# A change to a kernel

A Trainium2 kernel in raw Bass. Each change is traced through the code before it is run; then its result is given, and at the end why.

## The kernel

This version passes the check below. Parts that the changes do not touch are left out, as marked.

~~~python
import concourse.bass as bass
from concourse import mybir
from contextlib import ExitStack
def adaln_ffn_kernel(nc: bass.Bass, x, cond, fside, w0, b0, w1, b1, w2, b2, mixw, mixb, ffa, ffb, ffr,
                     convw, ctxw, wmain, lora_a, lora_b, gw1, gb1, gamma, beta, gw2, gb2, out):
    fp32 = mybir.dt.float32
    fp32r = mybir.dt.float32r
    ALU = mybir.AluOpType
    ACT = mybir.ActivationFunctionType
    AXX = mybir.AxisListType.X
    P = 128
    NB, C, H = x.shape
    K0 = mixw.shape[0]
    E0, R0 = ffa.shape[0], ffa.shape[1]
    ER0 = E0 * R0
    UC = ER0 + E0
    SCALE0 = 16.0 / float(R0) ** 0.5
    E1, R1 = lora_a.shape[0], lora_a.shape[2]
    ER1 = E1 * R1
    G1 = gw1.shape[0]
    GC = G1 + ER1
    TAPS = convw.shape[2]
    CG = convw.shape[1]
    CAPACITY = int(3.0 * NB * C / E1)
    ALPHA = 1.0 / R1
    EPS = 1e-05
    BT = P // C
    NT = 4
    NS = NB // (BT * NT)
    Q = 4
    M = H // Q
    HC = H // P
    SH = 3
    ST = NT * H
    x_v = x.rearrange("(s t b) c h -> s (b c) t h", t=NT, b=BT)
    out_v = out.rearrange("(n b) c h -> n (b c) h", b=BT)
    ctx = ExitStack()
    with ctx:
        def sb(name, shape, dt=fp32):
            return ctx.enter_context(nc.sbuf_tensor(name, shape, dt))
        def sem(name):
            return ctx.enter_context(nc.semaphore(name))
        def row(v, axis, n):
            v = v.unsqueeze(axis)
            shape = list(v.shape)
            shape[axis] = n
            return v.broadcast_to(shape)
        def wait(eng, s, value):
            if not isinstance(value, int) or value > 0:
                eng.wait_ge(s, value)
# ... lines 51 to 56 left out
        xs = [sb(f"xs{i}", [P, NT, H]) for i in range(2)]
# ... lines 58 to 65 left out
        pm = sb("pm", [P, HC, UC])
        rs = sb("rs", [P, UC])
        b_hi = sb("b_hi", [P, H], fp32r)
        b_lo = sb("b_lo", [P, H], fp32r)
        ga = sb("ga", [P, Q, GC])
# ... lines 71 to 73 left out
        gw2bd = sb("gw2bd", [P, NT, E1])
        ident = sb("ident", [P, P])
        ones = sb("ones", [P, P])
# ... lines 77 to 107 left out
        def early(parts, shape):
            n = 1
            for d in shape:
                n *= d
            a = y_all[0:parts, at[0]:at[0] + n]
            at[0] += n
            assert at[0] <= NS * ST
            if len(shape) == 1:
                return a
            names = "abcd"[:len(shape)]
            return a.rearrange(f"p ({' '.join(names)}) -> p {' '.join(names)}",
                               **{k: d for k, d in zip(names[1:], shape[1:])})
        wn = early(P, [HC, H])
        wk = early(K0, [C, C])
# ... lines 122 to 125 left out
        gw1n = early(G1, [H])
        gw2n = early(E1, [NT, G1])
# ... lines 128 to 131 left out
        condT = early(P, [P])
# ... lines 133 to 139 left out
        ctxn = early(C, [P])
        ctxT = early(P, [C])
        ctxb = early(P, [C])
        fsb = early(P, [C])
# ... lines 144 to 151 left out
        def pb(name):
            return ctx.enter_context(nc.psum_tensor(name, [P, 512], fp32))
        ps_a = [pb("ps_a0"), pb("ps_a1")]
        ps_t = pb("ps_t")
        ps_v = pb("ps_v")
        ps_d = [pb("ps_d0"), pb("ps_d1")]
        ps_c = pb("ps_c")
        ps_g = pb("ps_g")
        cbias = nc.dram_tensor("cbias", (NB * C,), fp32).ap()
        s_x = [sem(f"x_loaded{i}") for i in range(2)]
        s_bias = [sem(f"bias_loaded{i}") for i in range(2)]
        s_ld = {n: sem(f"ld_{n}") for n in ("cond", "w0", "w1", "w2", "b0", "b1", "b2", "side", "aw", "mixw", "mixb", "bn", "w", "gate", "ctx", "conv",
                                            "lora", "lora_a", "rows")}
# ... lines 165 to 167 left out
        s_zero = sem("zeros_ready")
        names = ("condT", "pm", "h1", "ctxT", "b", "h2", "gw1", "att", "ctx", "rs", "attT", "mix0", "mix1")
        s_sp = {n: sem(f"setup_ps_{n}") for n in names}
        s_ss = {n: sem(f"setup_sb_{n}") for n in names}
        s_wps, s_whi, s_wlo = sem("w_ps"), sem("w_hi"), sem("w_lo")
        s_mps, s_msa, s_msd = sem("mix_ps"), sem("mix_copied_act"), sem("mix_copied_dve")
        s_mbps, s_mbsb = sem("mixbias_ps"), sem("mixbias_sb")
# ... lines 175 to 177 left out
        s_attd, s_atte = sem("att_shifted"), sem("att_exp")
        s_xtp, s_xt = sem("xT_ps"), sem("xT_copied")
        s_up, s_u = sem("u_ps"), sem("u_copied")
        s_bd, s_vb = sem("mixbd_ready"), sem("vbias_ready")
        s_vp, s_v = sem("v_ps"), sem("v_ready")
        s_df0, s_ex0 = sem("gate0_shifted"), sem("gate0_exp")
        s_c0 = sem("gate0_chain")
        s_gm, s_gtp, s_gt = sem("gm_ready"), sem("gmT_ps"), sem("gmT_copied")
# ... lines 186 to 201 left out
        s_lp, s_yo = sem("lora_ps"), [sem(f"out_ready{i}") for i in range(NT)]
        s_out = [sem(f"out_stored{i}") for i in range(NT)]
        ltw = [xs[0][:, i, :] for i in range(2)]
        lt = [xs[1][:, i, :] for i in range(2)]
        lt_hi = [wt_hi[:, i, :] for i in range(2)]
        lt_lo = [wt_lo[:, i, :] for i in range(2)]
        yo = [xT[:, t, :, :].rearrange("p c m -> p (c m)") for t in range(NT)]
        ps_l = [ps_d[0], ps_d[1], ps_c, ps_g]
        MG = C // 4
        ps_m = [ps_c, ps_g, ps_d[0], ps_d[1]]
        def chain(eng, s, base):
            n = [0]
            def link(ins):
                n[0] += 1
                ins.then_inc(s, 1)
                eng.wait_ge(s, base + n[0])
            return link, n
        N_C0, N_C1, N_C2 = 13, 9, 14
        def steps(eng, step, first, last):
            for s in range(first, 2):
                step(s, s % 2, s // 2)
            with eng.Fori(1, NS // 2 - 1) as k:
                step(k * 2, 0, k)
                step(k * 2 + 1, 1, k)
            for s in range(NS - 2, last + 1):
                step(s, s % 2, s // 2)
        def has(s, ahead):
            return not isinstance(s, int) or 0 <= s + ahead < NS
        def upto(count, most):
            return min(count, most) if isinstance(count, int) else count
        block = ctx.enter_context(nc.Block())
        @block.sync
        def _(sp):
            sp.dma_start(condn, cond).then_inc(s_ld["cond"], 16)
            sp.dma_start(w0n, w0).then_inc(s_ld["w0"], 16)
            sp.dma_start(w1n, w1).then_inc(s_ld["w1"], 16)
            sp.dma_start(w2n, w2).then_inc(s_ld["w2"], 16)
            sp.dma_start(xs[0][:, :, :], x_v[0]).then_inc(s_x[0], 16)
            sp.dma_start(ctxn, ctxw).then_inc(s_ld["ctx"], 16)
            sp.dma_start(wk, mixw.rearrange("k o i a -> k o (i a)")).then_inc(s_ld["mixw"], 16)
            sp.dma_start(mbn, row(mixb, 1, BT)).then_inc(s_ld["mixb"], 16)
            for e in range(E0):
                sp.dma_start(bn[:, :, e * R0:(e + 1) * R0],
                             ffb[e].rearrange("(c p) r -> p c r", p=P)).then_inc(s_ld["bn"], 16)
            for g in range(C // CG):
                sp.dma_start(cwt[g * CG:(g + 1) * CG, :, :],
                             convw[g * CG:(g + 1) * CG].rearrange("o i k -> i o k")).then_inc(s_ld["conv"], 16)
            sp.dma_start(gw1n, gw1).then_inc(s_ld["gate"], 16)
            sp.dma_start(gw2n, row(gw2, 1, NT)).then_inc(s_ld["gate"], 16)
            sp.dma_start(xs[1][:, :, :], x_v[1]).then_inc(s_x[1], 16)
            sp.dma_start(lbn, lora_b.rearrange("e r h -> (e r) h")).then_inc(s_ld["lora"], 16)
            sp.dma_start(wn, wmain.rearrange("(c p) h -> p c h", p=P)).then_inc(s_ld["w"], 16)
            for e in range(E1):
                sp.dma_start(ga[:, :, G1 + e * R1:G1 + (e + 1) * R1],
                             lora_a[e].rearrange("(m q) r -> m q r", q=Q)).then_inc(s_ld["lora_a"], 16)
            wait(sp, s_cbias, 16)
            sp.dma_start(bias[0][:, :, :, :].rearrange("p t b c -> p (t b c)"),
                         cbias[0:NT * P].partition_broadcast(P)).then_inc(s_bias[0], 16)
            def step(s, par, k):
                if has(s, 0) and has(s, 2):
                    wait(sp, s_x1, s * NT + NT)
                    sp.dma_start(xs[par][:, :, :],
                                 x_v[bass.ds(s + 2, 1)].rearrange("s p t h -> p (s t) h")).then_inc(s_x[par], 16)
                if has(s, 0) and has(s, 1):
                    wait(sp, s_o1, s * NT)
                    sp.dma_start(bias[1 - par][:, :, :, :].rearrange("p t b c -> p (t b c)"),
                                 cbias[bass.ds((s + 1) * (NT * P), NT * P)].partition_broadcast(P))\
                      .then_inc(s_bias[1 - par], 16)
            steps(sp, step, -1, NS - 1)
            with sp.Fori(0, NS) as s:
                for t in range(NT):
                    sp.wait_ge(s_yo[t], s + 1)
                    sp.dma_start(out_v[bass.ds(s * NT + t, 1)].rearrange("n p h -> p (n h)"), yo[t])\
                      .then_inc(s_out[t], 16)
            for t in range(NT):
                sp.wait_ge(s_out[t], 16 * NS)
        @block.gpsimd
        def _(pool):
            pool.memset(ident[:, :], 0.0).then_inc(s_id, 1)
            pool.memset(ones[:, :], 1.0).then_inc(s_id, 1)
            pool.memset(repmask[:, :], 1.0).then_inc(s_id, 1)
            pool.memset(gq, 1.0).then_inc(s_id, 1)
            pool.memset(upper[:, :, :], 1.0).then_inc(s_id, 1)
            pool.wait_ge(s_id, 5)
            pool.affine_select(out=ident[:, :], in_=ident[:, :], compare_op=ALU.not_equal, fill=1.0, base=0,
                               pattern=[[-1, P]], channel_multiplier=1).then_inc(s_const, 1)
            pool.affine_select(out=repmask[:, :], in_=repmask[:, :], compare_op=ALU.is_ge, fill=0.0, base=0,
# ... lines 289 to 298 left out
            pool.dma_start(b2b, b2.partition_broadcast(P)).then_inc(s_ld["b2"], 16)
            pool.dma_start(fsb, fside.partition_broadcast(P)).then_inc(s_ld["side"], 16)
            for e in range(E0):
                pool.memset(sel0[:, e:e + 1], 2.0 - e)
# ... lines 303 to 306 left out
            pool.memset(cnt[:, :, :], 0.0).then_inc(s_const, 1)
            pool.memset(taps, 0.0).then_inc(s_zero, 1)
            for i in range(2):
                pool.memset(xp[i][:, :, :, 0:1], 0.0)
                pool.memset(xp[i][:, :, :, M + 1:M + 2], 0.0).then_inc(s_zero, 1)
            pool.memset(gw2bd[:, :, :], 0.0).then_inc(s_zero, 1)
            for d, src in ((gb1_b, gb1), (gamma_b, gamma), (beta_b, beta), (gb2_b, gb2)):
                pool.dma_start(d[:, :], src.partition_broadcast(P)).then_inc(s_ld["rows"], 16)
            def mixing(u):
                wait(pool, s_vp, u)
                pool.tensor_tensor(
                    mixbd[:, :, :, :],
                    mix_all[:, :, bass.ds(u * (NT * BT), NT * BT)].rearrange("p o (t r) -> p t r o", r=BT),
                    row(row(repmask[:, :], 1, NT), 3, C), ALU.mult).then_inc(s_bd, 1)
                wait(pool, s_v, u)
                pool.tensor_tensor(vb[:, :, :], row(mixbias[:, bass.ds(u * NT, NT)], 2, UC),
                                   row(rs[:, :], 1, NT), ALU.mult).then_inc(s_vb, 1)
            pool.wait_ge(s_ld["bn"], 16 * E0)
            pool.tensor_copy(bn2, row(bn, 2, 2)).then_inc(s_bn, 1)
            pool.wait_ge(s_const, 5)
            pool.wait_ge(s_msa, MG // 2)
            pool.wait_ge(s_msd, MG // 2)
            pool.wait_ge(s_mbsb, 1)
            pool.wait_ge(s_ss["rs"], 1)
            mixing(0)
            mixing(1)
            def step(s, par, k):
                if has(s, 2):
                    mixing(s + 2)
                if has(s, 0):
                    for t in range(NT):
                        pool.wait_ge(s_o1h, s * NT + t + 1)
                        pool.tensor_tensor(o1l[t % 2][:, :, :], o1[t % 2][:, :, :, :].rearrange("p q b c -> p q (b c)"),
                                           o1h[t % 2][:, :, :].bitcast(fp32), ALU.subtract).then_inc(s_o1l, 1)
                    pool.wait_ge(s_var, s + 1)
                    pool.tensor_tensor(small[:, 16, :], small[:, 15, :], mhalf[:, :], ALU.pow).then_inc(s_rstd, 1)
            steps(pool, step, 0, NS - 1)
            def weigh(u, buffer):
                pool.wait_ge(s_w, 2 if not isinstance(u, int) or u > 0 else 1)
                wait(pool, s_ltp, u - 1)
                pool.tensor_tensor(
                    ltw[buffer].rearrange("p (t e r) -> p t e r", t=NT, e=E1),
                    tmp_all[:, bass.ds(u * (NT * ER1), NT * ER1)].rearrange("p (t e r) -> p t e r", t=NT, e=E1),
                    row(wst_all[:, bass.ds(u * NT, NT), 0, :], 3, R1), ALU.mult).then_inc(s_lt, 1)
            weigh(0, 0)
            def split(s, par, k):
                if has(s, 2):
                    weigh(s + 2, par)
                if has(s, 1):
                    pool.wait_ge(s_lth, s + 2)
                    wait(pool, s_lp, s * NT)
                    pool.tensor_tensor(lt_lo[1 - par][:, :], lt[1 - par][:, :], lt_hi[1 - par][:, :].bitcast(fp32),
                                       ALU.subtract).then_inc(s_ltl, 1)
            steps(pool, split, -1, NS - 1)
        @block.scalar
        def _(act):
            act.dma_start(b0c, b0.rearrange("(p a) -> p a", a=1)).then_inc(s_ld["b0"], 16)
            act.dma_start(aw[0:ER0], ffa.rearrange("e r h -> (e r) h")).then_inc(s_ld["aw"], 16)
            act.dma_start(aw[ER0:UC], ffr).then_inc(s_ld["aw"], 16)
            act.dma_start(b1c, b1.rearrange("(p a) -> p a", a=1)).then_inc(s_ld["b1"], 16)
            def x_transposed(u, tiles=range(NT)):
                for t in tiles:
                    act.wait_ge(s_xtp, u * NT + t + 1)
                    if t == 0:
                        wait(act, s_up, u)
                    nc.scalar.activation(xT[:, t, :, :].rearrange("p c m -> p (c m)"), ps_a[t % 2][:, :],
                                         ACT.Copy).then_inc(s_xt, 1)
            def u_out(u):
                act.wait_ge(s_up, u + 1)
                wait(act, s_vp, u)
                nc.scalar.activation(u_sb[:, :, :].rearrange("p t c -> p (t c)"), ps_a[0][:, 0:NT * UC],
                                     ACT.Copy).then_inc(s_u, 1)
            def gate0_exp(u):
                act.wait_ge(s_df0, u + 1)
                nc.scalar.activation(sc0[:, 1, :, :], sc0[:, 0, :, :], ACT.Exp).then_inc(s_ex0, 1)
            act.wait_ge(s_sp["h1"], 1)
            act.wait_ge(s_ld["b0"], 16)
            nc.scalar.activation(h1, ps_t[:, 0:P], ACT.Gelu, bias=b0c).then_inc(s_ss["h1"], 1)
            act.wait_ge(s_sp["h2"], 1)
            act.wait_ge(s_ld["b1"], 16)
            nc.scalar.activation(h2, ps_t[:, 0:P], ACT.Gelu, bias=b1c).then_inc(s_ss["h2"], 1)
            act.wait_ge(s_attd, 1)
            nc.scalar.activation(atte, att, ACT.Exp).then_inc(s_atte, 1)
            x_transposed(0, (0, 1))
            act.wait_ge(s_sp["mix0"], 1)
            nc.scalar.activation(mixn[:, 0:C // 2, :, :],
                                 row(ps_d[0][:, :].rearrange("p (o i) -> p o i", i=C), 2, BT), ACT.Copy)\
              .then_inc(s_ss["mix0"], 1)
            x_transposed(0, (2, 3))
            for g in range(0, MG, 2):
                act.wait_ge(s_mps, g + 1)
                nc.scalar.activation(mix_all[:, 4 * g:4 * g + 4, :].rearrange("p o b -> p (o b)"),
                                     ps_m[g % 4][:, :], ACT.Copy).then_inc(s_msa, 1)
            u_out(0)
            act.wait_ge(s_ss["ctx"], 1)
            act.dma_start(cbias.rearrange("(b c) -> b c", c=C), ctxb).then_inc(s_cbias, 16)
            x_transposed(1, (0, 1))
            gate0_exp(0)
            x_transposed(1, (2, 3))
            u_out(1)
            def w_hi(q):
                act.wait_ge(s_wps, q + 1)
                nc.scalar.activation(wt_hi[:, q, :].rearrange("p (q m) -> p q m", q=Q),
                                     ps_d[q % 2][:, :].rearrange("p (m q) -> p q m", q=Q),
                                     ACT.Copy).then_inc(s_whi, 1)
            def step(s, par, k):
                def o_hi(t):
                    act.wait_ge(s_o1, s * NT + t + 1)
                    wait(act, s_mp, s * NT + max(t - 1, 0))
                    nc.scalar.activation(o1h[t % 2][:, :, :], o1[t % 2][:, :, :, :].rearrange("p q b c -> p q (b c)"),
                                         ACT.Copy).then_inc(s_o1h, 1)
                def ga_out(t):
                    act.wait_ge(s_gp, s * NT + t + 1)
                    if t == 0:
                        wait(act, s_h, s)
                    nc.scalar.activation(hs[:, t, :], ps_g[:, 0:G1], ACT.Copy)
                    nc.scalar.activation(tmp_all[:, bass.ds((s * NT + t) * ER1, ER1)], ps_g[:, G1:GC],
                                         ACT.Copy).then_inc(s_g, 1)
                def copies(n, base):
                    for i in range(base, base + n):
                        b, q = i // Q, i % Q
                        last = nc.scalar.activation(
                            xp[1 - par][C * q:C * q + C, b, :, 1:M + 1],
                            y_all[C * b:C * b + C, bass.ds((s + 1) * ST, ST)]
                            .rearrange("p (t q m) -> p t q m", t=NT, q=Q)[:, :, q, :], ACT.Copy)
                    return last
# ... lines 433 to 436 left out
                if has(s, 0):
                    o_hi(0)
                    ga_out(0)
                if isinstance(s, int) and s == 0:
                    w_hi(2)
                    w_hi(3)
# ... lines 443 to 478 left out
            def split(s, par, k):
                if has(s, 1):
                    act.wait_ge(s_ltp, s + 2)
                    wait(act, s_lp, s * NT)
                    wait(act, s_ltl, s)
                    nc.scalar.activation(lt_hi[1 - par][:, :], ps_a[1 - par][:, :], ACT.Copy)
                    nc.scalar.activation(lt[1 - par][:, :], ps_a[1 - par][:, :], ACT.Copy).then_inc(s_lth, 1)
            steps(act, split, -1, NS - 1)
        @block.vector
        def _(dve):
            link, n = chain(dve, s_sd, 0)
            V = nc.vector
            qm = "p (m q) -> p q m"
            mq = "p (q m) -> p q m"
            def gates0(u):
                link, n = chain(dve, s_c0, u * N_C0)
                dve.wait_ge(s_vp, u + 1)
                dve.wait_ge(s_vb, u + 1)
                V.tensor_tensor(v[:, :, :], ps_v[:, 0:NT * UC].rearrange("p (t c) -> p t c", t=NT), vb[:, :, :],
                                ALU.add).then_inc(s_v, 1)
                dve.wait_ge(s_v, u + 1)
                lg = v[:, :, ER0:UC]
                link(V.reduce_max(small[:, 0, :], lg, AXX))
                V.tensor_tensor(sc0[:, 0, :, :], lg, row(small[:, 0, :], 2, E0), ALU.subtract).then_inc(s_df0, 1)
                link(V.tensor_tensor(pair0[:, 0], row(lg, 2, E0), row(lg, 3, E0), ALU.is_gt))
                link(V.tensor_tensor(pair0[:, 1], pair0[:, 0], row(upper[:, 0:E0, 0:E0], 1, NT), ALU.mult))
                link(V.reduce_sum(sc0[:, 2], pair0[:, 1], AXX))
                link(V.reduce_sum(sc0[:, 3], pair0[:, 1].rearrange("p t e j -> p t j e"), AXX))
                link(V.tensor_tensor(sc0[:, 4], sc0[:, 2], sc0[:, 3], ALU.subtract))
                link(V.tensor_tensor(sc0[:, 5], sc0[:, 4], row(sel0[:, :], 1, NT), ALU.is_lt))
                dve.wait_ge(s_ex0, u + 1)
                link(V.tensor_tensor(sc0[:, 6], sc0[:, 1], sc0[:, 5], ALU.mult))
                link(V.reduce_sum(small[:, 1, :], sc0[:, 6], AXX))
                link(V.reciprocal(small[:, 2, :], small[:, 1, :]))
                link(V.scalar_tensor_tensor(out=sc0[:, 7], in0=sc0[:, 6], scalar=SCALE0,
                                            in1=row(small[:, 2, :], 2, E0), op0=ALU.mult, op1=ALU.mult))
                link(V.tensor_tensor(gm[:, :, :].rearrange("p t (e r) -> p t e r", e=E0),
                                     v[:, :, 0:ER0].rearrange("p t (e r) -> p t e r", e=E0),
                                     row(sc0[:, 7], 3, R0), ALU.mult))
                wait(dve, s_gtp, u)
                link(V.tensor_copy(gms[:, :, 0, :].bitcast(fp32r), gm[:, :, :]))
                V.tensor_tensor(gms[:, :, 1, :], gm[:, :, :], gms[:, :, 0, :], ALU.subtract).then_inc(s_gm, 1)
                assert n[0] == N_C0, n[0]
            dve.wait_ge(s_const, 3)
            V.tensor_reduce(gmask, gq.rearrange("p r g -> p g r"), axis=AXX, op=ALU.add)
            dve.wait_ge(s_sp["condT"], 1)
            V.tensor_copy(condT, ps_c[:, 0:P]).then_inc(s_ss["condT"], 1)
            dve.wait_ge(s_sp["pm"], 1)
            V.tensor_copy(pm[:, :, :].rearrange("p c u -> p (c u)"), ps_d[0][:, 0:HC * UC]).then_inc(s_ss["pm"], 1)
            dve.wait_ge(s_sp["att"], 1)
            dve.wait_ge(s_ld["b2"], 16)
            link(V.tensor_tensor(att, ps_t[:, 0:K0], b2b, ALU.add))
            link(V.reduce_max(sm[:, 0:1], att, AXX))
            V.tensor_scalar(att, att, sm[:, 0:1], None, ALU.subtract).then_inc(s_attd, 1)
            dve.wait_ge(s_atte, 1)
            link(V.reduce_sum(sm[:, 1:2], atte, AXX))
            link(V.reciprocal(sm[:, 2:3], sm[:, 1:2]))
            V.tensor_scalar(att, atte, sm[:, 2:3], None, ALU.mult).then_inc(s_ss["att"], 1)
            dve.wait_ge(s_sp["attT"], 1)
            V.tensor_copy(attT, ps_v[0:K0, 0:P]).then_inc(s_ss["attT"], 1)
            dve.wait_ge(s_sp["ctxT"], 1)
            V.tensor_copy(ctxT, ps_g[:, 0:C]).then_inc(s_ss["ctxT"], 1)
            dve.wait_ge(s_ld["conv"], 16 * (C // CG))
            dve.wait_ge(s_zero, 1)
            for q in range(Q):
                last = V.tensor_copy(taps[C * q:C * q + C, :, Q - 1 - q:Q - 1 - q + TAPS], cwt)
            link(last)
            for j in range(SH):
                for p in range(Q):
                    last = V.tensor_tensor(cw[:, j, p, :].rearrange("i (g o) -> i g o", o=CG),
                                           row(taps[:, :, Q * j - p + Q - 1], 1, C // CG), row(gmask, 2, CG), ALU.mult)
            last.then_inc(s_cw, 1)
            dve.wait_ge(s_sp["mix1"], 1)
            V.tensor_copy(mixn[:, C // 2:C, :, :], row(ps_d[1][:, :].rearrange("p (o i) -> p o i", i=C), 2, BT))\
             .then_inc(s_ss["mix1"], 1)
            dve.wait_ge(s_sp["rs"], 1)
            V.tensor_copy(rs[:, :], ps_c[:, 0:UC]).then_inc(s_ss["rs"], 1)
            dve.wait_ge(s_sp["ctx"], 1)
            dve.wait_ge(s_ld["side"], 16)
            V.tensor_tensor(ctxb, ps_g[:, 0:C], fsb, ALU.add).then_inc(s_ss["ctx"], 1)
            dve.wait_ge(s_mbps, 1)
            for r in range(BT):
                last = V.tensor_copy(mixbias[C * r:C * r + C, :],
                                     ps_v[C * r:C * r + C, 128:128 + NB].rearrange("p (n r) -> p n r", r=BT)[:, :, r])
            last.then_inc(s_mbsb, 1)
            dve.wait_ge(s_sp["gw1"], 1)
            dve.wait_ge(s_zero, 4)
            for t in range(NT):
                V.tensor_copy(gw2bd[G1 * t:G1 * t + G1, t, :], ps_a[1][G1 * t:G1 * t + G1, Q * G1:Q * G1 + E1])
            V.tensor_copy(ga[:, :, 0:G1], ps_a[1][:, 0:Q * G1].rearrange("p (q g) -> p q g", q=Q))\
             .then_inc(s_ss["gw1"], 1)
            for g in range(1, MG, 2):
                dve.wait_ge(s_mps, g + 1)
                V.tensor_copy(mix_all[:, 4 * g:4 * g + 4, :].rearrange("p o b -> p (o b)"),
                              ps_m[g % 4][:, :]).then_inc(s_msd, 1)
            dve.wait_ge(s_sp["b"], 1)
            link(V.tensor_copy(b_hi[:, :].rearrange(mq, q=Q), ps_t[:, :].rearrange(qm, q=Q)))
            V.tensor_tensor(b_lo[:, :].rearrange(mq, q=Q), ps_t[:, :].rearrange(qm, q=Q),
                            b_hi[:, :].bitcast(fp32).rearrange(mq, q=Q), ALU.subtract).then_inc(s_ss["b"], 1)
            dve.wait_ge(s_ld["lora"], 16)
            link(V.tensor_copy(lb_hi[:, :].rearrange(mq, q=Q), lbn.rearrange(qm, q=Q)))
            V.tensor_tensor(lb_lo[:, :].rearrange(mq, q=Q), lbn.rearrange(qm, q=Q),
                            lb_hi[:, :].bitcast(fp32).rearrange(mq, q=Q), ALU.subtract).then_inc(s_lb, 1)
            gates0(0)
            dve.wait_ge(s_ld["rows"], 16 * 4)
            def step(s, par, k):
                def o_out(t):
                    dve.wait_ge(s_cp, s * NT + t + 1)
                    wait(dve, s_gp, s * NT + max(t - 1, 0))
                    wait(dve, s_o1l, s * NT + max(t - 1, 0))
                    if t == 0:
                        dve.wait_ge(s_bias[par], 16 * (k + 1))
                    V.tensor_tensor(o1[t % 2][:, :, :, :].rearrange("m p b o -> m b p o"),
                                    ps_c[:, :].rearrange("m (b p o) -> m b p o", b=BT, p=Q),
                                    row(bias[par][:, t, :, :], 2, Q), ALU.add).then_inc(s_o1, 1)
                def y_out(t):
                    dve.wait_ge(s_mp, s * NT + t + 1)
                    yt = y_all[:, bass.ds(s * ST + t * H, H)]
                    V.tensor_tensor(yt, ps_d[t % 2][:, :], yt, ALU.add).then_inc(s_y, 1)
                def x1_out(t):
                    dve.wait_ge(s_dp, (s + 1) * NT + t + 1)
                    V.tensor_tensor(y_all[:, bass.ds((s + 1) * ST + t * H, H)].rearrange("p (q m) -> p q m", q=Q),
                                    ps_d[t % 2][:, :].rearrange("p (q m) -> p q m", q=Q),
                                    xs[1 - par][:, t, :].rearrange("p (m q) -> p q m", q=Q), ALU.add)\
                     .then_inc(s_x1, 1)
                def copies(n, base):
                    for i in range(base, base + n):
                        b, q = i // Q, i % Q
                        last = V.tensor_scalar(
                            xp[1 - par][C * q:C * q + C, b, :, 1:M + 1],
                            y_all[C * b:C * b + C, bass.ds((s + 1) * ST, ST)]
                            .rearrange("p (t q m) -> p t q m", t=NT, q=Q)[:, :, q, :], 1.0, None, ALU.mult)
                    return last
                if has(s, 0):
                    o_out(0)
                if isinstance(s, int) and s == 0:
                    for q in range(Q):
                        dve.wait_ge(s_whi, q + 1)
# ... lines 617 to 631 left out
                if has(s, -1):
                    link, n = chain(dve, s_c2, (s - 1) * N_C2)
                    dve.wait_ge(s_rp, s)
                    V.tensor_tensor(sc1[:, 0], ps_v[:, 0:NT * E1].rearrange("p (t e) -> p t e", t=NT),
                                    row(gb2_b[:, :], 1, NT), ALU.add).then_inc(s_r, 1)
                    dve.wait_ge(s_r, s)
                    link(V.reduce_max(small[:, 4, :], sc1[:, 0], AXX))
# ... lines 639 to 662 left out
                if has(s, 1):
                    copies(5 if isinstance(s, int) and s == -1 else 3, 5).then_inc(s_xpd, 1)
                if has(s, 0):
                    y_out(1)
                if has(s, 2):
                    gates0(s + 2)
                if has(s, 0):
# ... lines 670 to 687 left out
                    wait(dve, s_htp, s)
                    V.tensor_scalar(hr[:, :, :], ha[:, :, :], 0.0, None, ALU.max).then_inc(s_h, 1)
                    assert n[0] == N_C1, n[0]
                    if not has(s, 1):
# ... lines 692 to 697 left out
            for part in (wst_all[:, 0:NT], wst_all[:, NT:NS * NT]):
                link(V.tensor_tensor(part, part, row(allowed[:, :, :], 1, part.shape[1]), ALU.mult))
                V.tensor_tensor(part[:, :, 0, :], part[:, :, 0, :], part[:, :, 1, :], ALU.add).then_inc(s_w, 1)
            dve.wait_ge(s_y, NS * NT)
            def finish(s, par, k):
                if has(s, 0):
                    for t in range(NT):
                        dve.wait_ge(s_lp, s * NT + t + 1)
                        wait(dve, s_out[t], s * 16)
                        V.tensor_tensor(yo[t].rearrange(qm, q=Q), ps_l[t][:, :].rearrange(mq, q=Q),
                                        y_all[:, bass.ds(s * ST + t * H, H)].rearrange(mq, q=Q),
                                        ALU.add).then_inc(s_yo[t], 1)
            steps(dve, finish, 0, NS - 1)
        @block.tensor
        def _(pe):
            T = nc.tensor
            idp = ident[:, :]
            def t1(u, bank_x, t):
                for c in range(HC):
                    last = T.transpose(ps_a[t % 2][:, c * P:(c + 1) * P], bank_x[:, t, c * P:(c + 1) * P], idp)
                last.then_inc(s_xtp, 1)
            def u_products(u):
                pe.wait_ge(s_xt, u * NT + NT)
                for t in range(NT):
                    for c in range(HC):
                        last = T.matmul(ps_a[0][:, t * UC:(t + 1) * UC], xT[:, t, c, :], pm[:, c, :],
                                        start=(c == 0), stop=(c == HC - 1))
                last.then_inc(s_up, 1)
            def mix(u):
                pe.wait_ge(s_u, u + 1)
                pe.wait_ge(s_bd, u + 1)
                wait(pe, s_v, u)
                wait(pe, s_r, u - 2)
                for t in range(NT):
                    last = T.matmul(ps_v[:, t * UC:(t + 1) * UC],
                                    mixbd[:, t, :, :].rearrange("p r o -> p (r o)"), u_sb[:, t, :],
                                    start=True, stop=True)
                last.then_inc(s_vp, 1)
            pe.wait_ge(s_const, 1)
            pe.wait_ge(s_ld["cond"], 16)
            T.transpose(ps_c[:, 0:P], condn, idp).then_inc(s_sp["condT"], 1)
            pe.wait_ge(s_ld["w0"], 16)
            pe.wait_ge(s_ss["condT"], 1)
            T.matmul(ps_t[:, 0:P], w0n, condT, start=True, stop=True).then_inc(s_sp["h1"], 1)
            pe.wait_ge(s_ld["aw"], 32)
            for c in range(HC):
                last = T.transpose(ps_d[0][:, c * UC:(c + 1) * UC], aw[:, c * P:(c + 1) * P], ident[0:UC, 0:UC])
            last.then_inc(s_sp["pm"], 1)
            pe.wait_ge(s_ld["w1"], 16)
            pe.wait_ge(s_ss["h1"], 1)
            T.matmul(ps_t[:, 0:P], w1n, h1, start=True, stop=True).then_inc(s_sp["h2"], 1)
            pe.wait_ge(s_ld["w2"], 16)
            pe.wait_ge(s_ss["h2"], 1)
            T.matmul(ps_t[:, 0:K0], h2, w2n, start=True, stop=True).then_inc(s_sp["att"], 1)
            pe.wait_ge(s_x[0], 16)
            t1(0, xs[0], 0)
            t1(0, xs[0], 1)
            pe.wait_ge(s_ld["ctx"], 16)
            T.transpose(ps_g[:, 0:C], ctxn, ident[0:C, 0:C]).then_inc(s_sp["ctxT"], 1)
            pe.wait_ge(s_ss["att"], 1)
            T.transpose(ps_v[0:K0, 0:P], att, idp).then_inc(s_sp["attT"], 1)
            pe.wait_ge(s_ss["attT"], 1)
            pe.wait_ge(s_ld["mixw"], 16)
            for i in range(2):
                T.matmul(ps_d[i][:, :], attT, wk[:, i * (C // 2):(i + 1) * (C // 2), :].rearrange("k o i -> k (o i)"),
                         start=True, stop=True).then_inc(s_sp[f"mix{i}"], 1)
            pe.wait_ge(s_ld["mixb"], 16)
            T.matmul(ps_v[:, P:P + NB], mbn.rearrange("k r o -> k (r o)"), attT, start=True, stop=True)\
             .then_inc(s_mbps, 1)
            pe.wait_ge(s_ss["pm"], 1)
            for c in range(HC):
                last = T.matmul(ps_c[:, 0:UC], ones[:, :], pm[:, c, :], start=(c == 0), stop=(c == HC - 1))
            last.then_inc(s_sp["rs"], 1)
            pe.wait_ge(s_ss["ctxT"], 1)
            T.matmul(ps_g[:, 0:C], condT, ctxT, start=True, stop=True).then_inc(s_sp["ctx"], 1)
            for t in (2, 3):
                pe.wait_ge(s_xt, t - 1)
                t1(0, xs[0], t)
            pe.wait_ge(s_bn, 1)
            for c in range(HC):
                last = T.transpose(ps_t[:, c * P:(c + 1) * P], bn2[:, c, :, :].rearrange("p d e -> p (d e)"), idp)
            last.then_inc(s_sp["b"], 1)
            pe.wait_ge(s_ld["gate"], 32)
            pe.wait_ge(s_xt, NT)
            for q in range(Q):
                last = T.transpose(ps_a[1][:, q * G1:(q + 1) * G1],
                                   gw1n.rearrange("p (m q) -> p q m", q=Q)[:, q, :], ident[0:G1, 0:G1])
            T.transpose(ps_a[1][:, Q * G1:Q * G1 + E1], gw2n.rearrange("e t c -> e (t c)"), ident[0:E1, 0:E1])\
             .then_inc(s_sp["gw1"], 1)
            for g in range(MG):
                if g < 4:
                    pe.wait_ge(s_ss[("rs", "ctx", "mix0", "mix1")[g]], 1)
                elif g % 2 == 0:
                    pe.wait_ge(s_msa, g // 2 - 1)
                else:
                    pe.wait_ge(s_msd, g // 2 - 1)
                pe.wait_ge(s_ss["mix0" if g < MG // 2 else "mix1"], 1)
                for o in range(4):
                    last = T.transpose(ps_m[g % 4][:, o * NB:(o + 1) * NB],
                                       mixn[:, 4 * g + o, :, :].rearrange("b r i -> b (r i)"), idp)
                last.then_inc(s_mps, 1)
            u_products(0)
            pe.wait_ge(s_x[1], 16)
            pe.wait_ge(s_u, 1)
            t1(1, xs[1], 0)
            pe.wait_ge(s_ss["gw1"], 1)
            t1(1, xs[1], 1)
            pe.wait_ge(s_mbsb, 1)
            mix(0)
            for t in (2, 3):
                pe.wait_ge(s_xt, NT + t - 1)
                t1(1, xs[1], t)
            u_products(1)
            def step(s, par, k):
                def conv(t):
                    if t == 0:
                        pe.wait_ge(s_xpd, s + 1)
                        pe.wait_ge(s_xpa, s + 1)
                    wait(pe, s_o1, s * NT + t)
                    for b in range(BT):
                        for j in range(SH):
                            last = T.matmul(ps_c[:, b * P:(b + 1) * P], xp[par][:, b, t, j:j + M],
                                            cw[:, j, :, :].rearrange("p q o -> p (q o)"),
                                            start=(j == 0), stop=(j == SH - 1))
                    last.then_inc(s_cp, 1)
                def gates(t):
                    pe.wait_ge(s_o1, s * NT + t + 1)
                    wait(pe, s_g, s * NT + t)
                    for q in range(Q):
                        last = T.matmul(ps_g[:, 0:GC], o1[t % 2][:, q, :, :].rearrange("p b c -> p (b c)"),
                                        ga[:, q, :], start=(q == 0), stop=(q == Q - 1))
                    last.then_inc(s_gp, 1)
                def main(t):
                    pe.wait_ge(s_o1l, s * NT + t + 1)
                    if t < 2 and has(s, 1):
                        pe.wait_ge(s_x1, (s + 1) * NT + 3 + t)
                    else:
# ... lines 835 to 842 left out
                def delta(t):
                    if t < 2:
                        wait(pe, s_y, s * NT)
                        wait(pe, s_x1, s * NT + NT)
                    else:
                        pe.wait_ge(s_x1, (s + 1) * NT + t - 1)
                    lhs = gmT[:, t * P:(t + 1) * P]
                    T.matmul(ps_d[t % 2][:, :], lhs, b_hi[:, :], start=True, stop=False)
                    T.matmul(ps_d[t % 2][:, :], lhs, b_lo[:, :], start=False, stop=True).then_inc(s_dp, 1)
                def w_transposed(q):
                    if q < 2:
                        pe.wait_ge(s_ld["w"], 16)
                        pe.wait_ge(s_x1, NT - 1 + q)
                    else:
                        pe.wait_ge(s_wlo, q - 1)
                    for c in range(HC):
                        last = T.transpose(ps_d[q % 2][:, c * P:(c + 1) * P],
                                           wn[:, c, :].rearrange("p (m q) -> p q m", q=Q)[:, q, :], idp)
                    last.then_inc(s_wps, 1)
                if isinstance(s, int) and s == 0:
                    pe.wait_ge(s_cw, 1)
                    pe.wait_ge(s_zero, 4)
                    pe.wait_ge(s_ld["lora_a"], 16 * E1)
                if has(s, 0):
                    conv(0)
                if has(s, 1):
                    pe.wait_ge(s_gm, s + 2)
                    wait(pe, s_ht, s - 1)
                    for t in range(NT):
                        last = T.transpose(ps_t[:, t * P:(t + 1) * P],
# ... lines 873 to 876 left out
                if has(s, -1):
                    pe.wait_ge(s_h, s)
                    pe.wait_ge(s_gt, upto(s + 2, NS))
                    T.transpose(ps_t[:, 0:P], hr[:, :, :].rearrange("p t g -> p (t g)"), idp).then_inc(s_htp, 1)
                if isinstance(s, int) and s == 0:
                    w_transposed(2)
                    w_transposed(3)
                if has(s, 1):
                    pe.wait_ge(s_gt, s + 2)
                    if isinstance(s, int) and s == 0:
                        pe.wait_ge(s_wlo, Q)
                    delta(0)
                    delta(1)
                if has(s, -1):
                    pe.wait_ge(s_ht, s)
                    pe.wait_ge(s_v, upto(s + 2, NS))
                    T.matmul(ps_v[:, 0:NT * E1], hT[:, :], gw2bd[:, :, :].rearrange("p t e -> p (t e)"),
                             start=True, stop=True).then_inc(s_rp, 1)
                if has(s, 1):
                    delta(2)
                    delta(3)
                if has(s, 0) and has(s, 2):
                    pe.wait_ge(s_x[par], 16 * (k + 2))
                    for t in range(NT):
                        if t == 0:
                            wait(pe, s_u, s + 2)
                        wait(pe, s_xt, (s + 2) * NT + max(t - 1, 0))
                        t1(s + 2, xs[par], t)
                if has(s, 0):
# ... lines 906 to 930 left out
            T.matmul(ps_v[:, 0:2 * E1], ones[:, :], cnt1[:, :, :].rearrange("p c e -> p (c e)"),
                     start=True, stop=True).then_inc(s_cntp, 1)
            pe.wait_ge(s_lb, 1)
            def lora(s, par, k):
# ... lines 935 to 950 left out
_INS = ['x', 'cond_128', 'fside_S_0', 'L0_cond_W0', 'L0_cond_b0', 'L0_cond_W1', 'L0_cond_b1', 'L0_cond_W2',
# ... lines 952 to 954 left out
def kernel(**inputs):
# ... lines 956 to 961 left out
    for name in _INS:
        a = _np.ascontiguousarray(inputs[name])
        arrays[f"in_{name}_dram"] = a
        args.append(nc.dram_tensor(f"in_{name}_dram", a.shape, _mybir.dt.from_np(a.dtype), kind="ExternalInput").ap())
    shape = _np.shape(inputs['x'])
    args.append(nc.dram_tensor("out_dram", shape, _mybir.dt.float32, kind="ExternalOutput").ap())
# ... lines 968 to 971 left out
~~~

## The check

Each version is built for the chip and then run in the instruction-level simulator with its race detector on. The run must end, and the outputs must be finite and agree with the reference within bounds. A version can fail by a data race, a semaphore race, a deadlock, NaN or inf, wrong values, a read of memory that it has not written, or a refusal by the build. The simulator fills memory that was never written with NaN and refuses most reads of bytes that still belong to an earlier tile.

## Change 1, to the kernel above

~~~diff
--- before.py
+++ after.py
@@ -208,6 +208,7 @@
         yo = [xT[:, t, :, :].rearrange("p c m -> p (c m)") for t in range(NT)]
         ps_l = [ps_d[0], ps_d[1], ps_c, ps_g]
         MG = C // 4
+        GWC = NT * UC
         ps_m = [ps_c, ps_g, ps_d[0], ps_d[1]]
         def chain(eng, s, base):
             n = [0]
@@ -236,9 +237,8 @@
             sp.dma_start(w0n, w0).then_inc(s_ld["w0"], 16)
             sp.dma_start(w1n, w1).then_inc(s_ld["w1"], 16)
             sp.dma_start(w2n, w2).then_inc(s_ld["w2"], 16)
+            sp.dma_start(wk, mixw.rearrange("k o i a -> k o (i a)")).then_inc(s_ld["mixw"], 16)
             sp.dma_start(xs[0][:, :, :], x_v[0]).then_inc(s_x[0], 16)
-            sp.dma_start(ctxn, ctxw).then_inc(s_ld["ctx"], 16)
-            sp.dma_start(wk, mixw.rearrange("k o i a -> k o (i a)")).then_inc(s_ld["mixw"], 16)
             sp.dma_start(mbn, row(mixb, 1, BT)).then_inc(s_ld["mixb"], 16)
             for e in range(E0):
                 sp.dma_start(bn[:, :, e * R0:(e + 1) * R0],
@@ -246,6 +246,7 @@
             for g in range(C // CG):
                 sp.dma_start(cwt[g * CG:(g + 1) * CG, :, :],
                              convw[g * CG:(g + 1) * CG].rearrange("o i k -> i o k")).then_inc(s_ld["conv"], 16)
+            sp.dma_start(ctxn, ctxw).then_inc(s_ld["ctx"], 16)
             sp.dma_start(gw1n, gw1).then_inc(s_ld["gate"], 16)
             sp.dma_start(gw2n, row(gw2, 1, NT)).then_inc(s_ld["gate"], 16)
             sp.dma_start(xs[1][:, :, :], x_v[1]).then_inc(s_x[1], 16)
@@ -318,6 +319,8 @@
                     mixbd[:, :, :, :],
                     mix_all[:, :, bass.ds(u * (NT * BT), NT * BT)].rearrange("p o (t r) -> p t r o", r=BT),
                     row(row(repmask[:, :], 1, NT), 3, C), ALU.mult).then_inc(s_bd, 1)
+                if isinstance(u, int) and u == 0:
+                    pool.wait_ge(s_ss["rs"], 1)
                 wait(pool, s_v, u)
                 pool.tensor_tensor(vb[:, :, :], row(mixbias[:, bass.ds(u * NT, NT)], 2, UC),
                                    row(rs[:, :], 1, NT), ALU.mult).then_inc(s_vb, 1)
@@ -327,7 +330,6 @@
             pool.wait_ge(s_msa, MG // 2)
             pool.wait_ge(s_msd, MG // 2)
             pool.wait_ge(s_mbsb, 1)
-            pool.wait_ge(s_ss["rs"], 1)
             mixing(0)
             mixing(1)
             def step(s, par, k):
@@ -387,23 +389,22 @@
             nc.scalar.activation(h2, ps_t[:, 0:P], ACT.Gelu, bias=b1c).then_inc(s_ss["h2"], 1)
             act.wait_ge(s_attd, 1)
             nc.scalar.activation(atte, att, ACT.Exp).then_inc(s_atte, 1)
-            x_transposed(0, (0, 1))
             act.wait_ge(s_sp["mix0"], 1)
             nc.scalar.activation(mixn[:, 0:C // 2, :, :],
                                  row(ps_d[0][:, :].rearrange("p (o i) -> p o i", i=C), 2, BT), ACT.Copy)\
               .then_inc(s_ss["mix0"], 1)
-            x_transposed(0, (2, 3))
+            x_transposed(0, (0, 1))
             for g in range(0, MG, 2):
                 act.wait_ge(s_mps, g + 1)
                 nc.scalar.activation(mix_all[:, 4 * g:4 * g + 4, :].rearrange("p o b -> p (o b)"),
                                      ps_m[g % 4][:, :], ACT.Copy).then_inc(s_msa, 1)
+            x_transposed(0, (2, 3))
             u_out(0)
+            x_transposed(1)
+            gate0_exp(0)
+            u_out(1)
             act.wait_ge(s_ss["ctx"], 1)
             act.dma_start(cbias.rearrange("(b c) -> b c", c=C), ctxb).then_inc(s_cbias, 16)
-            x_transposed(1, (0, 1))
-            gate0_exp(0)
-            x_transposed(1, (2, 3))
-            u_out(1)
             def w_hi(q):
                 act.wait_ge(s_wps, q + 1)
                 nc.scalar.activation(wt_hi[:, q, :].rearrange("p (q m) -> p q m", q=Q),
@@ -536,8 +537,6 @@
             V.tensor_scalar(att, atte, sm[:, 2:3], None, ALU.mult).then_inc(s_ss["att"], 1)
             dve.wait_ge(s_sp["attT"], 1)
             V.tensor_copy(attT, ps_v[0:K0, 0:P]).then_inc(s_ss["attT"], 1)
-            dve.wait_ge(s_sp["ctxT"], 1)
-            V.tensor_copy(ctxT, ps_g[:, 0:C]).then_inc(s_ss["ctxT"], 1)
             dve.wait_ge(s_ld["conv"], 16 * (C // CG))
             dve.wait_ge(s_zero, 1)
             for q in range(Q):
@@ -551,22 +550,11 @@
             dve.wait_ge(s_sp["mix1"], 1)
             V.tensor_copy(mixn[:, C // 2:C, :, :], row(ps_d[1][:, :].rearrange("p (o i) -> p o i", i=C), 2, BT))\
              .then_inc(s_ss["mix1"], 1)
-            dve.wait_ge(s_sp["rs"], 1)
-            V.tensor_copy(rs[:, :], ps_c[:, 0:UC]).then_inc(s_ss["rs"], 1)
-            dve.wait_ge(s_sp["ctx"], 1)
-            dve.wait_ge(s_ld["side"], 16)
-            V.tensor_tensor(ctxb, ps_g[:, 0:C], fsb, ALU.add).then_inc(s_ss["ctx"], 1)
             dve.wait_ge(s_mbps, 1)
             for r in range(BT):
                 last = V.tensor_copy(mixbias[C * r:C * r + C, :],
                                      ps_v[C * r:C * r + C, 128:128 + NB].rearrange("p (n r) -> p n r", r=BT)[:, :, r])
             last.then_inc(s_mbsb, 1)
-            dve.wait_ge(s_sp["gw1"], 1)
-            dve.wait_ge(s_zero, 4)
-            for t in range(NT):
-                V.tensor_copy(gw2bd[G1 * t:G1 * t + G1, t, :], ps_a[1][G1 * t:G1 * t + G1, Q * G1:Q * G1 + E1])
-            V.tensor_copy(ga[:, :, 0:G1], ps_a[1][:, 0:Q * G1].rearrange("p (q g) -> p q g", q=Q))\
-             .then_inc(s_ss["gw1"], 1)
             for g in range(1, MG, 2):
                 dve.wait_ge(s_mps, g + 1)
                 V.tensor_copy(mix_all[:, 4 * g:4 * g + 4, :].rearrange("p o b -> p (o b)"),
@@ -575,11 +563,24 @@
             link(V.tensor_copy(b_hi[:, :].rearrange(mq, q=Q), ps_t[:, :].rearrange(qm, q=Q)))
             V.tensor_tensor(b_lo[:, :].rearrange(mq, q=Q), ps_t[:, :].rearrange(qm, q=Q),
                             b_hi[:, :].bitcast(fp32).rearrange(mq, q=Q), ALU.subtract).then_inc(s_ss["b"], 1)
+            dve.wait_ge(s_sp["gw1"], 1)
+            dve.wait_ge(s_zero, 4)
+            for t in range(NT):
+                V.tensor_copy(gw2bd[G1 * t:G1 * t + G1, t, :], ps_v[G1 * t:G1 * t + G1, GWC + Q * G1:GWC + Q * G1 + E1])
+            V.tensor_copy(ga[:, :, 0:G1], ps_v[:, GWC:GWC + Q * G1].rearrange("p (q g) -> p q g", q=Q))\
+             .then_inc(s_ss["gw1"], 1)
             dve.wait_ge(s_ld["lora"], 16)
             link(V.tensor_copy(lb_hi[:, :].rearrange(mq, q=Q), lbn.rearrange(qm, q=Q)))
             V.tensor_tensor(lb_lo[:, :].rearrange(mq, q=Q), lbn.rearrange(qm, q=Q),
                             lb_hi[:, :].bitcast(fp32).rearrange(mq, q=Q), ALU.subtract).then_inc(s_lb, 1)
+            dve.wait_ge(s_sp["rs"], 1)
+            V.tensor_copy(rs[:, :], ps_c[:, 0:UC]).then_inc(s_ss["rs"], 1)
+            dve.wait_ge(s_sp["ctxT"], 1)
+            V.tensor_copy(ctxT, ps_g[:, 0:C]).then_inc(s_ss["ctxT"], 1)
             gates0(0)
+            dve.wait_ge(s_sp["ctx"], 1)
+            dve.wait_ge(s_ld["side"], 16)
+            V.tensor_tensor(ctxb, ps_g[:, 0:C], fsb, ALU.add).then_inc(s_ss["ctx"], 1)
             dve.wait_ge(s_ld["rows"], 16 * 4)
             def step(s, par, k):
                 def o_out(t):
@@ -749,44 +750,28 @@
             pe.wait_ge(s_ld["w2"], 16)
             pe.wait_ge(s_ss["h2"], 1)
             T.matmul(ps_t[:, 0:K0], h2, w2n, start=True, stop=True).then_inc(s_sp["att"], 1)
-            pe.wait_ge(s_x[0], 16)
-            t1(0, xs[0], 0)
-            t1(0, xs[0], 1)
-            pe.wait_ge(s_ld["ctx"], 16)
-            T.transpose(ps_g[:, 0:C], ctxn, ident[0:C, 0:C]).then_inc(s_sp["ctxT"], 1)
             pe.wait_ge(s_ss["att"], 1)
             T.transpose(ps_v[0:K0, 0:P], att, idp).then_inc(s_sp["attT"], 1)
             pe.wait_ge(s_ss["attT"], 1)
             pe.wait_ge(s_ld["mixw"], 16)
             for i in range(2):
+                if i == 0:
+                    pe.wait_ge(s_ss["pm"], 1)
                 T.matmul(ps_d[i][:, :], attT, wk[:, i * (C // 2):(i + 1) * (C // 2), :].rearrange("k o i -> k (o i)"),
                          start=True, stop=True).then_inc(s_sp[f"mix{i}"], 1)
             pe.wait_ge(s_ld["mixb"], 16)
             T.matmul(ps_v[:, P:P + NB], mbn.rearrange("k r o -> k (r o)"), attT, start=True, stop=True)\
              .then_inc(s_mbps, 1)
-            pe.wait_ge(s_ss["pm"], 1)
-            for c in range(HC):
-                last = T.matmul(ps_c[:, 0:UC], ones[:, :], pm[:, c, :], start=(c == 0), stop=(c == HC - 1))
-            last.then_inc(s_sp["rs"], 1)
-            pe.wait_ge(s_ss["ctxT"], 1)
-            T.matmul(ps_g[:, 0:C], condT, ctxT, start=True, stop=True).then_inc(s_sp["ctx"], 1)
-            for t in (2, 3):
-                pe.wait_ge(s_xt, t - 1)
-                t1(0, xs[0], t)
+            pe.wait_ge(s_x[0], 16)
+            t1(0, xs[0], 0)
+            t1(0, xs[0], 1)
             pe.wait_ge(s_bn, 1)
             for c in range(HC):
                 last = T.transpose(ps_t[:, c * P:(c + 1) * P], bn2[:, c, :, :].rearrange("p d e -> p (d e)"), idp)
             last.then_inc(s_sp["b"], 1)
-            pe.wait_ge(s_ld["gate"], 32)
-            pe.wait_ge(s_xt, NT)
-            for q in range(Q):
-                last = T.transpose(ps_a[1][:, q * G1:(q + 1) * G1],
-                                   gw1n.rearrange("p (m q) -> p q m", q=Q)[:, q, :], ident[0:G1, 0:G1])
-            T.transpose(ps_a[1][:, Q * G1:Q * G1 + E1], gw2n.rearrange("e t c -> e (t c)"), ident[0:E1, 0:E1])\
-             .then_inc(s_sp["gw1"], 1)
             for g in range(MG):
                 if g < 4:
-                    pe.wait_ge(s_ss[("rs", "ctx", "mix0", "mix1")[g]], 1)
+                    pe.wait_ge(s_ss[("condT", "condT", "mix0", "mix1")[g]], 1)
                 elif g % 2 == 0:
                     pe.wait_ge(s_msa, g // 2 - 1)
                 else:
@@ -796,16 +781,32 @@
                     last = T.transpose(ps_m[g % 4][:, o * NB:(o + 1) * NB],
                                        mixn[:, 4 * g + o, :, :].rearrange("b r i -> b (r i)"), idp)
                 last.then_inc(s_mps, 1)
+            for t in (2, 3):
+                pe.wait_ge(s_xt, t - 1)
+                t1(0, xs[0], t)
+            pe.wait_ge(s_ld["gate"], 32)
+            for q in range(Q):
+                last = T.transpose(ps_v[:, GWC + q * G1:GWC + (q + 1) * G1],
+                                   gw1n.rearrange("p (m q) -> p q m", q=Q)[:, q, :], ident[0:G1, 0:G1])
+            T.transpose(ps_v[:, GWC + Q * G1:GWC + Q * G1 + E1], gw2n.rearrange("e t c -> e (t c)"),
+                        ident[0:E1, 0:E1]).then_inc(s_sp["gw1"], 1)
             u_products(0)
-            pe.wait_ge(s_x[1], 16)
-            pe.wait_ge(s_u, 1)
-            t1(1, xs[1], 0)
-            pe.wait_ge(s_ss["gw1"], 1)
-            t1(1, xs[1], 1)
+            pe.wait_ge(s_msa, 3)
+            for c in range(HC):
+                last = T.matmul(ps_c[:, 0:UC], ones[:, :], pm[:, c, :], start=(c == 0), stop=(c == HC - 1))
+            last.then_inc(s_sp["rs"], 1)
+            pe.wait_ge(s_msd, 3)
+            pe.wait_ge(s_ld["ctx"], 16)
+            T.transpose(ps_g[:, 0:C], ctxn, ident[0:C, 0:C]).then_inc(s_sp["ctxT"], 1)
             pe.wait_ge(s_mbsb, 1)
             mix(0)
-            for t in (2, 3):
-                pe.wait_ge(s_xt, NT + t - 1)
+            pe.wait_ge(s_ss["ctxT"], 1)
+            T.matmul(ps_g[:, 0:C], condT, ctxT, start=True, stop=True).then_inc(s_sp["ctx"], 1)
+            pe.wait_ge(s_x[1], 16)
+            for t in range(NT):
+                if t == 0:
+                    pe.wait_ge(s_u, 1)
+                pe.wait_ge(s_xt, NT + max(t - 1, 0))
                 t1(1, xs[1], t)
             u_products(1)
             def step(s, par, k):
@@ -860,6 +861,7 @@
                                            wn[:, c, :].rearrange("p (m q) -> p q m", q=Q)[:, q, :], idp)
                     last.then_inc(s_wps, 1)
                 if isinstance(s, int) and s == 0:
+                    pe.wait_ge(s_ss["gw1"], 1)
                     pe.wait_ge(s_cw, 1)
                     pe.wait_ge(s_zero, 4)
                     pe.wait_ge(s_ld["lora_a"], 16 * E1)
~~~

### Trace

1. The hunks, in order.
- `GWC = NT * UC`: a column offset into `ps_v`.
- SP: the `wk` load moves ahead of `xs[0]`; the `ctxn` load moves after the conv loads.
- Pool: the `s_ss["rs"]` wait moves into `mixing(0)`, before the `vb` product.
- ACT: the `mix0` copy goes first, then `x_transposed(0,(0,1))`, the `ps_m` copies, `x_transposed(0,(2,3))`, `u_out(0)`, `x_transposed(1)` whole, `gate0_exp(0)`, `u_out(1)`, and the `cbias` store.
- DVE: the `ctxT`, `rs`, `gw1` and `ctxb` evacuations move later; `gw1` now reads `ps_v[:, GWC:...]`.
- PE: setup is reordered, the `gw1` transposes go to `ps_v`, the `rs` matmul waits `s_msa >= 3`, the `ctxT` transpose waits `s_msd >= 3`, and step 0 waits `s_ss["gw1"]`.

2. Sizes. `t1` fills a 512-column bank with HC blocks of P, so H = 512, HC = 4, M = 128. The `mix` matmul writes `ps_d[i][:, :]` with (C/2)·C = 512 columns, so C = 32, BT = 4, MG = 8. The mix transposes put 4·NB columns in a bank, so NB = 128. `hr` as `(t g)` fills P, so G1 = 32. `bn2` transposes `(d e)` into P partitions, so 2·ER0 = 128 and ER0 = 64. UC = 64 + E0, so GWC is above 256. E0 and E1 are not printed; the end column GWC + 128 + E1 is 384 + 4·E0 + E1, within 512 for small expert counts, not closable exactly.

3. SP loads. `wk` is read on PE after `pe.wait_ge(s_ld["mixw"], 16)`, and `ctxn` after the moved `pe.wait_ge(s_ld["ctx"], 16)`. Each has its own semaphore and one DMA, so the order of issue does not matter.

4. New PE order: condT, h1, pm, h2, att, attT, mix0, mix1, mixbias matmul, t1(0,0..1), b, groups g = 0..7, t1(0,2..3), gw1 transposes, `u_products(0)`, rs, ctxT, `mix(0)`, ctx, t1(1,0..3), `u_products(1)`.
New DVE order: condT, pm, att, attT, cw, mix1, mixbias, odd g, b, gw1, lora, rs, ctxT, `gates0(0)`, ctxb.

5. Can ACT and PE wait on each other? The `mix0` copy needs `s_sp["mix0"]`, which PE reaches without ACT beyond h1, h2 and `atte`. `x_transposed(0,(0,1))` needs `s_xtp` 1, 2, given before the groups. PE g = 4 waits `s_msa >= 1` and g = 6 waits `s_msa >= 2`; ACT copies g = 0, 2 once `s_mps` is 1, 3. g = 5, 7 wait `s_msd` 1, 2, which DVE gives after the mixbias copies. t1(0,2..3) wait `s_xt` 1, 2, already given. `u_products(0)` waits `s_xt >= 4`, given after ACT's group loop. `mix(0)` needs `s_u >= 1` and `s_bd >= 1`; Pool's `mixbd` needs `s_msa`, `s_msd` at 4 and `s_mbsb`, and no longer `rs`. `gates0(0)` needs `s_vb >= 1`, which needs `s_ss["rs"]`, given earlier on DVE. ACT's `x_transposed(1)` needs `s_xtp` 5..8; PE gets there after `s_ss["ctxT"]`, which DVE gives before `gates0(0)`, and t1(1,t) waits `s_xt` 4, 4, 5, 6. `gate0_exp(0)` comes after, so DVE stalls at `s_ex0` but PE needs nothing from it until `u_products(1)` is issued. No cycle in the printed setup.

6. `ps_c` and `ps_g` in the groups. `ps_m = [ps_c, ps_g, ps_d[0], ps_d[1]]`. g = 0 writes `ps_c` after `s_ss["condT"]`, its last reader. g = 1 is the first writer of `ps_g`. The `rs` matmul overwrites `ps_c`, last filled by g = 4; ACT copies g = 0, 2, 4 as increments 1, 2, 3, so `s_msa >= 3` covers it. `ps_g` was last filled by g = 5, DVE's third copy, so `s_msd >= 3` covers the `ctxT` transpose. The `ctx` matmul waits `s_ss["ctxT"]`. These close.

7. `ps_d[0]` and `ps_t`. The `mix0` matmul now waits `s_ss["pm"]`. The `b` transposes overwrite `ps_t` after `s_ss["att"]`, which follows DVE's linked read of `ps_t[:, 0:K0]`.

8. `ps_a`. t1(0,2) and t1(0,3) wait for the copies of t = 0, 1. t1(1,0) waits `s_u >= 1` for `u_out(0)`. t1(1,1) waits `s_xt >= 4`, the copy of t = 3 from `ps_a[1]`, and DVE no longer reads that bank. The removed `s_ss["gw1"]` wait is not needed there.

9. `ps_v`, one tensor of [128, 512] fp32, which is one 2 KiB bank. The Trainium skill, PSUM — Partial Sum Buffer, states that two engines on one bank and quadrant at once collide even on disjoint columns, so guards go by bank and not by address. Both new accesses span 128 partitions.

First question: do the gw1 transposes wait for DVE's mixbias reads of `ps_v[.., 128:256]`? They wait only `s_ld["gate"]`, and `s_mbsb` is waited later. However, g = 5 waited `s_msd >= 1`, incremented by a DVE copy issued after the mixbias copies on DVE's in-order queue. That indirect order most likely covers it.

10. Second question: does `mix(0)` wait for DVE's gw1 reads? DVE reads `ps_v[:, GWC:GWC + Q * G1]` and the `gw2bd` slices after `s_sp["gw1"]`, signalling `s_ss["gw1"]`. PE then writes `ps_v[:, t * UC:(t + 1) * UC]` in `mix(0)`. The PE waits between the two:
- `s_xt >= 4`, `s_msa >= 3`, `s_u >= 1`: ACT, which in this stretch waits on no DVE instruction as late as gw1.
- `s_msd >= 3` and `s_mbsb >= 1`: DVE instructions that precede the gw1 copies.
- `s_ld["ctx"]`: a DMA.
- `s_bd >= 1`: Pool's `mixbd`, which waited `s_msa`, `s_msd >= 4`, `s_mbsb`, all before gw1 on DVE.
- `wait(pe, s_v, 0)` and `wait(pe, s_r, -2)` emit nothing, since the values are not positive.

Before the change, `pool.wait_ge(s_ss["rs"], 1)` stood ahead of `mixbd`. In the new DVE order `rs` follows gw1, so that placement would have ordered the pair, but the wait now sits after `.then_inc(s_bd, 1)`. `pe.wait_ge(s_ss["gw1"], 1)` appears only in step 0, and `s_ss["ctxT"]` is waited after `mix(0)`. Nothing orders the five DVE reads of the bank against the four `mix(0)` matmuls into it. The columns are disjoint (0..GWC against GWC onward), so the data bytes do not overlap; the fault is a bank conflict.

11. Remaining places. `ga[:, :, 0:G1]` and `gw2bd` are read in the steps, after the new `s_ss["gw1"]` wait at s = 0. Step 0's `conv(0)` overwrites `ps_c`; `rs` was copied before `s_ss["ctxT"]` on DVE, which PE waited for. `gates(0)` overwrites `ps_g` after `s_o1 >= 1`, and `o_out(0)` waits `s_bias[0]`, which follows the `cbias` store and so `s_ss["ctx"]`. The later `cbias` store waits on `ctxb`, after `gates0(0)`, which needs only `gate0_exp(0)` before it on ACT. Parts of `step` on ACT, DVE and PE are left out, including the s = -1 paths.

12. Weighing. No deadlock, unwritten read or illegal operand shows in the printed lines, and the column bound of step 2 is likely met. The missing order of step 10 holds on every schedule as a gap in the semaphore graph, though an actual overlap in time depends on timing. It comes before any step code. The forecast is a PSUM bank conflict on `ps_v` between `mix(0)` and the gw1 evacuation, with a pass possible if only overlapping bytes are flagged.

Verdict before the run: it fails with a data race (chance of passing: 27 in 100).

### Result

The version failed with a data race.

~~~text
PsumBankConflict: PSUM bank conflict (core 0): PE WRITE(ps_v) and the earlier DVE READ(ps_v) both use PSUM bank 3, partitions 0-31, and nothing orders them: the earlier instruction is DVE instruction #42 and engine PE is only synchronized with DVE instructions through #35.
Prior Instruction I-1146 : DVE TensorCopy out=[dt.float32@ga_set:[[640, 128], [160, 4], [1, 32]]] in=[dt.float32@ps_v_set+272:[[512, 128], [1, 128]]]  update:S[setup_sb_gw1]++1
Current Instruction I-2634 :  PE Matmult wait:S[mixbd_ready]>=1 out=[dt.float32@ps_v_set:[[512, 128], [1, 68]]] in=[dt.float32@u_sb_set:[[272, 128], [1, 68]], dt.float32@mixbd_set:[[512, 128], [1, 128]]] start_tensor_calc=True stop_tensor_calc=True tile_size=(128, 128) tile_position=(0, 0) 
~~~

## Trying a fix

Step 10 found it: DVE instruction #42, updating `setup_sb_gw1`, reads `ps_v` from column 272, while PE, synchronized only through DVE #35, writes columns 0 to 67 in `mix(0)`. The wait on `s_ss["gw1"]` must precede `mix(0)`; step 0 is too late.

~~~diff
--- before.py
+++ after.py
@@ -800,4 +800,5 @@
             T.transpose(ps_g[:, 0:C], ctxn, ident[0:C, 0:C]).then_inc(s_sp["ctxT"], 1)
             pe.wait_ge(s_mbsb, 1)
+            pe.wait_ge(s_ss["gw1"], 1)
             mix(0)
             pe.wait_ge(s_ss["ctxT"], 1)
~~~

The last DVE gw1 copy carries the increment, so its wait orders all five reads before the four `mix(0)` writes. DVE needs `s_sp["gw1"]`, `s_zero` at 4 and the odd groups and `b`, all supplied without `mix(0)`, so no cycle arises. The other printed reuses of `ps_a`, `ps_c`, `ps_g` and `ps_d` have waits. The remaining risk is a hidden fault in left-out step code or aliased setup buffers, which weighs modestly. Chance of passing: 87 in 100.

The patched version passed the check.

The run confirms that the order was missing before `mix(0)`. The patch cures the fault, though it was not run on a chip. It gives up the overlap of `mix(0)` with the DVE `b` and `gw1` copies. The step 0 wait on `s_ss["gw1"]` is now already met and could go. The `gw1` transposes still follow the mixbias reads only indirectly, through the `s_msd` waits of g = 5 and g = 7; a direct `s_mbsb` wait ahead of them would state that order.

## Why change 1 failed

The rule comes from the Trainium skill, PSUM — Partial Sum Buffer: two engines must be kept apart per bank and quadrant, whatever the address. In the kernel before the change the `gw1` copies read `ps_a[1]`, and the wait on `s_ss["gw1"]` preceded that bank's next writer, `t1(1, xs[1], 1)`.

The failed version could go wrong on a chip in any execute where the two accesses overlap in time (not run): that page reports `PSUM_COLLISION`, status 1004, and mostly wrong data for the reader.

The trace in hindsight. Step 10 decided it, with the right pair and the right list of waits. The result settles step 12's doubt: disjoint columns in one bank are flagged. It gives UC = 68, so E0 = 4 and step 2's end column is 400 + E1. The patched version keeps that layout and passes, so it fits.

Step 9's indirect order through `s_msd >= 1` held: the patched version leaves it as it was, and the `gw1` transposes were not flagged. Step 2 inferred sizes from bank widths, and step 11 left the omitted `step` lines open; the passing run covers them for the patched version.

To carry over. When a change moves a PSUM result into spare columns of a bank already in use, list the accesses that other engines make to that bank in the same quadrants, earlier and later. Check that each pair is ordered, by a direct wait or through other waits, since disjoint columns give no protection. A wait that guarded the old bank does not guard the new one unless it also stands ahead of the new bank's next access by the other engine.
